# A change to a kernel

A Trainium2 kernel in Tile. Each change is traced through the code before it is run; then its result is given, and at the end why.

## The kernel

This version passes the check below.

~~~python
from collections import deque
from contextlib import ExitStack
import numpy as np
import concourse.bass as bass
import concourse.tile as tile
from concourse import mybir
from concourse.masks import make_identity
from concourse._compat import with_exitstack
F32 = mybir.dt.float32
I32 = mybir.dt.int32
AF = mybir.ActivationFunctionType
OP = mybir.AluOpType
P = 128
LN_EPS = 1e-5
RMS_EPS = 1e-6
MIN_NORM = 1e-15
MAX_ARG = float(np.float32(1 - 1e-7))
MAX_NORM = 1.0 - 0.004
SERIES_BELOW = 0.25
BANKS = 8
class Buf:
    def __init__(self, make, slot=None, bank=False):
        self.make, self.slot, self.bank = make, slot, bank
        self.ap, self.uses, self.left = None, [], 0
    def __getitem__(self, i):
        return self.tile()[i]
    def tile(self):
        if self.ap is None:
            self.ap = self.make()
        return self.ap
class Op:
    __slots__ = ("eng", "us", "run", "stream", "n", "kb", "need", "then", "bufs", "opens", "id", "way")
    def __init__(self, eng, us, run, stream, n, kb):
        self.eng, self.us, self.run, self.stream, self.n, self.kb = eng, us, run, stream, n, kb
        self.need, self.then, self.bufs, self.opens, self.id, self.way = 0, [], (), None, 0, 0.0
class Plan:
    def __init__(self, flow):
        self.flow = flow
        ops = [o for s in flow.streams for o in s]
        self.need = [o.need for o in ops]
        self.at = [0.0] * len(ops)
        self.uses = {}
        self.clock = dict.fromkeys(flow.AHEAD, 0.75)
        self.queues = [{e: deque(o for o in s if o.eng == e) for e in self.clock} for s in flow.streams]
        self.banks = [0.0] * BANKS
        self.left, self.first, self.bus, self.done = len(ops), 0, 0.0, 0.0
        self.lands = [0.0] * flow.TRANSFERS
        self.past, self.order = None, []
    def copy(self):
        c = Plan.__new__(Plan)
        c.flow, c.need, c.at, c.uses = self.flow, self.need.copy(), self.at.copy(), self.uses.copy()
        c.clock, c.banks, c.lands = self.clock.copy(), self.banks.copy(), self.lands.copy()
        c.queues = [{e: d.copy() for e, d in q.items()} if self.first <= s < self.first + 2 * self.flow.WINDOW else q
                    for s, q in enumerate(self.queues)]
        c.left, c.first, c.bus, c.done = self.left, self.first, self.bus, self.done
        c.past, c.order = (self.past, self.order), []
        return c
    def advance(self, until, rank):
        flow, need, at, clock, banks = self.flow, self.need, self.at, self.clock, self.banks
        while self.left and clock["PE"] < until:
            best = None
            for s in range(self.first, min(self.first + flow.WINDOW, len(self.queues))):
                for e, q in self.queues[s].items():
                    opened = False
                    for _, o in zip(range(flow.AHEAD[e]), q):
                        t = max(clock[e], at[o.id])
                        if o.opens is not None:
                            if opened or not banks or need[o.id]:
                                opened = True
                                continue
                            t = max(t, banks[0])
                        elif need[o.id]:
                            continue
                        elif o.kb and e != "POOL":
                            t = max(t, self.lands[0])
                        key = (t, *rank(s, o))
                        if best is None or key < best[0]:
                            best = key, o
            if best is None:
                return False
            t, o = best[0][0], best[1]
            self.queues[o.stream][o.eng].remove(o)
            self.order.append(o)
            end = t + o.us
            clock[o.eng] = end
            if o.eng == "PE":
                self.done += o.us
            if o.opens is not None:
                banks.pop(0)
            for b in o.bufs:
                n = self.uses.get(b, b.left) - 1
                self.uses[b] = n
                if not n:
                    banks.append(end + flow.hop(o.eng, "PE"))
                    banks.sort()
            if o.kb:
                self.bus = max(self.bus, end + flow.DMA[0]) + o.kb / flow.DMA[1]
                end = self.bus + flow.DMA[2]
                if o.eng != "POOL":
                    self.lands = [*self.lands[1:], end]
            for u in o.then:
                need[u.id] -= 1
                at[u.id] = max(at[u.id], end + flow.hop(o.eng, u.eng))
            self.left -= 1
            while self.first < len(self.queues) and not any(self.queues[self.first].values()):
                self.first += 1
        return True
    def bound(self):
        now = self.clock["PE"]
        end = max(now - self.done + self.flow.work, *self.clock.values())
        for q in self.queues[self.first:]:
            for d in q.values():
                if d:
                    end = max(end, max(self.at[d[0].id], now) + d[0].way)
        return end
class Flow:
    AHEAD = {"PE": 32, "DVE": 10, "ACT": 10, "POOL": 4, "SP": 2}
    HOPS = {"from PE": 0.25, "to PE": 0.3, "else": 0.1}
    DMA = (2.0, 330.0, 1.0)
    TRANSFERS = 8
    WINDOW, STRETCH, WIDTH, LAG = 4, 25.0, 8, 40.0
    def __init__(self):
        self.streams, self.slots = [], {}
    def stream(self):
        self.ops = []
        self.streams.append(self.ops)
    def op(self, eng, us, run, w=(), r=(), kb=0):
        o = Op(eng, us, run, len(self.streams) - 1, len(self.ops), kb)
        before = set()
        for accesses, writes in ((r, False), (w, True)):
            for a in accesses:
                b, part = a if isinstance(a, tuple) else (a, None)
                if not b.uses and b.slot is not None:
                    ring = self.slots.setdefault(b.slot[0], deque(maxlen=b.slot[1]))
                    if len(ring) == b.slot[1]:
                        before.update(u[0] for u in ring[0].uses)
                    ring.append(b)
                for u, p, wr in b.uses:
                    if (wr or writes) and (p is None or part is None or p == part):
                        before.add(u)
        before.discard(o)
        touched = set()
        for accesses, writes in ((r, False), (w, True)):
            for a in accesses:
                b, part = a if isinstance(a, tuple) else (a, None)
                if b.bank and not b.uses:
                    o.opens = b
                b.uses.append((o, part, writes))
                if b not in touched:
                    touched.add(b)
                    b.left += 1
        o.bufs = [b for b in touched if b.bank]
        o.need = len(before)
        for u in before:
            u.then.append(o)
        self.ops.append(o)
    def hop(self, e, to):
        if e == to:
            return 0.0
        return self.HOPS["from PE" if e == "PE" else "to PE" if to == "PE" else "else"]
    def ways(self):
        for i, o in enumerate(o for s in self.streams for o in s):
            o.id = i
        path = {}
        for ops in self.streams:
            longest = 0.0
            for o in reversed(ops):
                path[o] = o.us + max((path[u] + self.hop(o.eng, u.eng) for u in o.then if u.stream == o.stream), default=0.0)
                o.way = longest = max(longest, path[o])
        self.work = sum(o.us for ops in self.streams for o in ops if o.eng == "PE")
    def issue(self):
        self.ways()
        ranks = (lambda s, o: (s, o.n), lambda s, o: (s if o.kb else -s, o.n), lambda s, o: (self.LAG * s - o.way, s, o.n))
        plans, until = [Plan(self)], 0.0
        while any(p.left for p in plans):
            until += self.STRETCH
            found = {}
            for p in plans:
                for rank in ranks:
                    c = p.copy()
                    if c.advance(until, rank):
                        found.setdefault((round(c.bound(), 3), c.left), c)
            plans = [found[k] for k in sorted(found)[:self.WIDTH]]
        p, parts = plans[0], []
        past = (p.past, p.order)
        while past is not None:
            parts.append(past[1])
            past = past[0]
        for part in reversed(parts):
            for o in part:
                o.run()
@with_exitstack
def kernel_body(
    ctx: ExitStack,
    tc: tile.TileContext,
    x: bass.AP,
    adj: bass.AP,
    nodemask: bass.AP,
    w_msg: bass.AP,
    w_ih: bass.AP,
    w_hh: bass.AP,
    b_ih: bass.AP,
    b_hh: bass.AP,
    epsilon: bass.AP,
    w1: bass.AP,
    b1: bass.AP,
    rms_w: bass.AP,
    w2: bass.AP,
    b2: bass.AP,
    att_w: bass.AP,
    att_b: bass.AP,
    a_w: bass.AP,
    a_b: bass.AP,
    out: bass.AP,
):
    nc = tc.nc
    B, N, D = x.shape
    L = w_msg.shape[0]
    H = w1.shape[1]
    assert 2 * N == P and D == 2 * P and H % P == 0 and B % 8 == 0
    NB = 4
    G = 2 * NB
    R = NB * P
    KD = D // P
    KH = H // P
    NG = B // G
    NBLK = B // 2
    NF = 3
    HR = R // 2
    const = ctx.enter_context(tc.tile_pool(name="const", bufs=1))
    work = ctx.enter_context(tc.tile_pool(name="work", bufs=1))
    small = ctx.enter_context(tc.tile_pool(name="small", bufs=2))
    psum = ctx.enter_context(tc.tile_pool(name="psum", bufs=BANKS, space=bass.MemoryType.PSUM))
    flow = Flow()
    quads = [slice(t * N, (t + 1) * N) for t in range(2)]
    def fixed(shape, name):
        return Buf(lambda: const.tile(shape, F32, name=name))
    def bank(name):
        return Buf(lambda: psum.tile([P, 512], F32, tag="bank", name=name), bank=True)
    def bufs(tag):
        return 2 if tag == "h" else 1
    def unit(tag, s, name, shape=(P, R), bufs=1):
        t = f"{tag}{s}"
        return Buf(lambda: work.tile(list(shape), F32, tag=t, name=name, bufs=bufs), slot=(t, bufs))
    def matmul(o, lhsT, rhs, k, nk):
        nc.tensor.matmul(o, lhsT, rhs, start=(k == 0), stop=(k == nk - 1))
    def pe(n, run, w, r):
        flow.op("PE", {512: 0.86, 256: 0.435, 257: 0.44, 128: 0.23}.get(n, 0.3), run, w, r)
    def turn(run, w, r):
        flow.op("PE", 0.11, run, w, r)
    def dve(n, run, w, r):
        flow.op("DVE", 0.16 + 0.00105 * n, run, w, r)
    def act(n, run, w, r):
        flow.op("ACT", 0.27 + 0.00077 * n, run, w, r)
    def pool(us, run, w, r=()):
        flow.op("POOL", us, run, w, r)
    x_rows = x.rearrange("(g b t) n d -> g (t n) b d", b=NB, t=2)
    out_rows = out.rearrange("(g b t) n d -> g (t n) b d", b=NB, t=2)
    adj_blocks = adj.rearrange("(g b t) i j -> g t i b j", b=NB, t=2)
    edge = [fixed([P, NB, P], f"edge{s}") for s in range(NF)]
    def blocks_of(t):
        return t.rearrange("p (b d) -> p b d", d=D)
    def tiles_of(t):
        return t.rearrange("p (b n) -> p b n", n=P)
    def over(t, n):
        return t.unsqueeze(1).to_broadcast([P, n, t.shape[-1]])
    loads = {}
    def load(g):
        s = g % NF
        xt = unit("B", s, f"x_{g}", (P, NB, D))
        flow.op("SP", 0.5, lambda: nc.sync.dma_start(xt.tile(), x_rows[g]), [xt], kb=512)
        for t in range(2):
            q = quads[t]
            flow.op("SP", 0.75, lambda q=q, t=t: nc.sync.dma_start(edge[s][q, :, q], adj_blocks[g, t]),
                    [(edge[s], t)], kb=64)
        loads[g] = xt
    flow.stream()
    for s in range(NF):
        nc.vector.memset(edge[s].tile(), 0.0)
    ident_t = const.tile([P, P], F32, name="ident")
    make_identity(nc, ident_t)
    ident = Buf(lambda: ident_t)
    ones = const.tile([P, 1], F32, name="ones")
    nc.vector.memset(ones, 1.0)
    one4 = const.tile([P, NB], F32, name="one4")
    nc.vector.memset(one4, 1.0)
    p_half = const.tile([P, NB], F32, name="p_half")
    nc.vector.memset(p_half, 0.5)
    m_half = const.tile([P, NB], F32, name="m_half")
    nc.vector.memset(m_half, -0.5)
    eps2 = const.tile([P, 2, NB], F32, name="eps2")
    nc.vector.memset(eps2[:, 0, :], LN_EPS)
    nc.vector.memset(eps2[:, 1, :], 0.0)
    pow2 = const.tile([P, 2, NB], F32, name="pow2")
    nc.vector.memset(pow2[:, 0, :], -0.5)
    nc.vector.memset(pow2[:, 1, :], 0.5)
    load(0)
    def gate_w(name):
        return fixed([P, KD, D], name)
    a12, na22, w_hn = gate_w("a12"), gate_w("na22"), gate_w("w_hn")
    a11, s1, s2, s3, s4, w_in = ([gate_w(f"{n}_{l}") for l in range(L)] for n in ("a11", "s1", "s2", "s3", "s4", "w_in"))
    wattT = fixed([P, KD, D + 3], "wattT")
    NV = 3 * KD
    NC = 2 * NV + 2 * KH
    cols = fixed([P, NC], "cols")
    half_b = fixed([P, NV], "half_b")
    nm = fixed([P, NBLK], "nm")
    vecs = fixed([NC, P], "vecs")
    nmr = fixed([NBLK, P], "nmr")
    at = 0
    for v, n in ((b_ih, NV), (b_hh, NV), (b1, KH), (rms_w, KH)):
        flow.op("POOL", 0.55, lambda v=v, n=n, at=at: nc.gpsimd.dma_start(
            vecs[at:at + n, :], v.rearrange("(c p) -> c p", p=P)), [(vecs, at)], kb=3)
        at += n
    flow.op("POOL", 0.55, lambda: nc.gpsimd.dma_start(nmr.tile(), nodemask.rearrange("(k t) n -> k (t n)", t=2)),
            [nmr], kb=32)
    S = NF - 1
    raw_of = {}
    def raw_in(src, eng, tag, i, n):
        q = {"SP": nc.sync, "ACT": nc.scalar}[eng]
        raw = unit(tag, S, f"raw_{src.tensor.name}{i}", (P, n, D), bufs(tag))
        flow.op(eng, 0.6, lambda: q.dma_start(
            raw.tile(), src.rearrange("(c p) d -> p c d", p=P)[:, 4 * i:4 * i + n, :]), [raw], kb=128 * n)
        raw_of[src.tensor.name, i] = raw
    wms = []
    def wm_in(l):
        wm = unit("UVZRU"[l], S - l // 4, f"wm{l}", (P, KD, D))
        flow.op("SP", 0.6, lambda: nc.sync.dma_start(
            wm.tile(), w_msg[l].rearrange("(k p) e -> p k e", p=P)), [wm], kb=256)
        wms.append(wm)
    raw_in(w_hh, "ACT", "h", 0, 4)
    raw_in(w_ih, "ACT", "A", 0, 4)
    raw_in(w_ih, "ACT", "B", 1, 2)
    warm = const.tile([P, NB], F32, name="warm")
    flow.op("ACT", 1.5, lambda: nc.scalar.activation(warm, one4, AF.Tanh))
    ps_x = bank("ps_x")
    for i in range(16):
        pe(128, lambda i=i: nc.tensor.transpose(ps_x[:, i % 4 * P:(i % 4 + 1) * P], ident.tile(), ident.tile()), [ps_x], [ident])
    raw_in(w_hh, "SP", "h", 1, 2)
    wm_in(0)
    load(1)
    for l in range(1, L):
        wm_in(l)
    raw_in(att_w, "SP", "adjT", 0, 2)
    ps_c = bank("ps_cols")
    turn(lambda: nc.tensor.transpose(ps_c[:, :NC], vecs.tile(), ident[:NC, :NC]), [ps_c], [vecs, ident])
    dve(32, lambda: nc.vector.tensor_copy(cols.tile(), ps_c[:, :NC]), [cols], [ps_c])
    ps_n = bank("ps_nm")
    turn(lambda: nc.tensor.transpose(ps_n[:, :NBLK], nmr.tile(), ident[:NBLK, :NBLK]), [ps_n], [nmr, ident])
    dve(32, lambda: nc.vector.tensor_copy(nm.tile(), ps_n[:, :NBLK]), [nm], [ps_n])
    def halves():
        nc.vector.tensor_add(half_b[:, :2 * KD], cols[:, :2 * KD], cols[:, NV:NV + 2 * KD])
        nc.vector.tensor_copy(half_b[:, 2 * KD:], cols[:, NV + 2 * KD:2 * NV])
        nc.vector.tensor_scalar(half_b.tile(), half_b.tile(), 0.5, None, OP.mult)
    dve(300, halves, [half_b], [cols])
    def turned(src, nf, out_of):
        for i in range((nf + 3) // 4):
            n = min(4, nf - 4 * i)
            for k in range(KD):
                ps = bank("ps_w")
                raw = raw_of[src.tensor.name, i]
                for c in range(n):
                    turn(lambda ps=ps, raw=raw, c=c, k=k: nc.tensor.transpose(
                        ps[:, c * P:(c + 1) * P], raw[:, c, k * P:(k + 1) * P], ident.tile()), [ps], [raw, ident])
                out_of(i, k, ps)
    def hh_out(i, k, ps):
        if i == 0:
            dve(256, lambda: nc.vector.tensor_copy(a12[:, k, :], ps[:, :D]), [(a12, k)], [ps])
            dve(256, lambda: nc.vector.tensor_scalar(na22[:, k, :], ps[:, D:], -1.0, None, OP.mult), [(na22, k)], [ps])
        else:
            dve(256, lambda: nc.vector.tensor_copy(w_hn[:, k, :], ps[:, :D]), [(w_hn, k)], [ps])
    wihT = [unit(("agg", "y")[k], S, f"wihT{k}", (P, 3 * D)) for k in range(KD)]
    def ih_out(i, k, ps):
        n = 512 if i == 0 else D
        act(n, lambda: nc.scalar.copy(wihT[k][:, i * 512:i * 512 + n], ps[:, :n]), [(wihT[k], i)], [ps])
    turned(w_hh, 3 * KD, hh_out)
    turned(w_ih, 3 * KD, ih_out)
    for l in range(L):
        ps = bank("ps_wmT")
        for e in range(KD):
            for k in range(KD):
                turn(lambda ps=ps, e=e, k=k, l=l: nc.tensor.transpose(
                    ps[:, (e * KD + k) * P:(e * KD + k + 1) * P], wms[l][:, k, e * P:(e + 1) * P], ident.tile()),
                    [ps], [wms[l], ident])
        wmT = unit("h", S, f"wmT{l}", (P, KD, D), 2)
        dve(512, lambda ps=ps, wmT=wmT: nc.vector.tensor_copy(
            wmT.tile(), ps.tile().rearrange("p (e d) -> p e d", d=D)), [wmT], [ps])
        a21 = unit("AB"[l % 2], S, f"a21_{l}", (P, KD, D))
        for k in range(KD):
            for i, n in ((0, 2 * D), (1, D)):
                ps = bank("ps_wmih")
                for e in range(KD):
                    pe(n, lambda ps=ps, wmT=wmT, e=e, k=k, i=i, n=n: matmul(
                        ps[:, :n], wmT[:, e, k * P:(k + 1) * P], wihT[e][:, i * 512:i * 512 + n], e, KD),
                        [ps], [wmT, (wihT[e], i)])
                for dst, at in (((a11[l], 0), (a21, D)) if i == 0 else ((w_in[l], 0),)):
                    act(256, lambda ps=ps, k=k, dst=dst, at=at: nc.scalar.copy(dst[:, k, :], ps[:, at:at + D]),
                        [(dst, k)], [ps])
        def sums(e, us, l=l, a21=a21):
            v = nc.vector if e == "DVE" else nc.gpsimd
            for o, x0, x1 in ((s1[l], a21, na22), (s2[l], s1[l], a11[l]), (s3[l], a11[l], a21), (s4[l], a12, s2[l])):
                flow.op(e, us, lambda o=o, x0=x0, x1=x1: v.tensor_sub(o.tile(), x0.tile(), x1.tile()), [o], [x0, x1])
        sums("DVE", 0.7) if l == 0 else sums("POOL", 1.32)
    w1s = fixed([P, KD, H], "w1s")
    flow.op("SP", 0.6, lambda: nc.sync.dma_start(w1s.tile(), w1.rearrange("(k p) h -> p k h", p=P)), [w1s], kb=1024)
    w2s = fixed([P, KH, D], "w2s")
    flow.op("SP", 0.6, lambda: nc.sync.dma_start(w2s.tile(), w2.rearrange("(k p) d -> p k d", p=P)), [w2s], kb=1024)
    turned(att_w, KD, lambda i, k, ps: dve(256, lambda: nc.vector.tensor_copy(wattT[:, k, :D], ps[:, :D]),
                                           [(wattT, k)], [ps]))
    def everywhere(v, n, name, more=0):
        t = fixed([P, n + more], name)
        flow.op("POOL", 0.55, lambda: nc.gpsimd.dma_start(
            t[:, :n], bass.AP(tensor=v.tensor, offset=v.offset, ap=[[0, P], [1, n]])), [t], kb=n / 2)
        return t
    eps_c = everywhere(epsilon, 1, "eps_c")
    b2_r = everywhere(b2, D, "b2_r")
    wb_r = everywhere(att_b, D, "wb_r", 3)
    a_r = everywhere(a_w, 2 * D, "a_r")
    ab_c = everywhere(a_b, 1, "ab_c")
    def bih(i):
        return cols[:, i:i + 1]
    def b1c(c):
        return cols[:, 2 * NV + c:2 * NV + c + 1]
    def rmsc(c):
        return cols[:, 2 * NV + KH + c:2 * NV + KH + c + 1]
    junk_d = fixed([P, D], "junk_d")
    junk_a = fixed([P, D], "junk_a")
    pool(0.11, lambda: nc.gpsimd.memset(wattT[:, :, D:D + 1], 0.0), [(wattT, D)])
    pool(0.11, lambda: nc.gpsimd.memset(wb_r[:, D:D + 1], 1.0), [wb_r])
    for i in range(2):
        for o, k in ((wattT[:, 0, :], 0), (wattT[:, 1, :], 1), (wb_r.tile(), None)):
            src = wb_r if k is None else (wattT, k)
            dve(256, lambda o=o, i=i: nc.vector.scalar_tensor_tensor(
                junk_d.tile(), o[:, :D], 1.0, a_r[:, i * D:(i + 1) * D], OP.mult, OP.mult,
                accum_out=o[:, D + 1 + i:D + 2 + i]), [src if k is None else (wattT, (k, i))], [src, a_r])
    def group(g):
        s = g % NF
        def tiny(name, shape=(P, NB), dt=F32):
            t = f"{name}{s}"
            return Buf(lambda: small.tile(list(shape), dt, tag=t, name=f"{name}_{g}"), slot=(t, 2))
        def u(tag, name, shape=(P, R)):
            return unit(tag, s, f"{name}_{g}", shape, bufs(tag))
        def rows(tag, name):
            return u(tag, name, (P, NB, D))
        def half(n):
            return slice(n * HR, (n + 1) * HR)
        def feats_of(dst, src, n):
            ps = bank("ps_T")
            for j in range(2):
                for c in range(KD):
                    turn(lambda j=j, c=c: nc.tensor.transpose(
                        ps[:, c * HR + j * P:c * HR + (j + 1) * P], src[:, 2 * n + j, c * P:(c + 1) * P], ident.tile()),
                        [ps], [(src, 2 * n + j)])
            act(512, lambda: nc.scalar.copy(dst[:, :, half(n)], blocks_of(ps.tile())), [(dst, n)], [ps])
        def rows_of(src, n):
            ps = bank("ps_hr")
            for j in range(2):
                for c in range(KD):
                    turn(lambda j=j, c=c: nc.tensor.transpose(
                        ps[:, j * D + c * P:j * D + (c + 1) * P],
                        src[:, c, (2 * n + j) * P:(2 * n + j + 1) * P], ident.tile()), [ps], [(src, n)])
            return ps
        def aggregate(dst, src, b0, n):
            ps = bank("ps_agg")
            for j in range(2):
                for c in range(KD):
                    pe(128, lambda j=j, c=c: matmul(
                        ps[:, c * HR + j * P:c * HR + (j + 1) * P], src[:, b0 + j, c * P:(c + 1) * P],
                        ed[:, 2 * n + j, :], 0, 1), [ps], [(src, b0 + j), ed])
            act(512, lambda: nc.scalar.copy(dst[:, :, half(n)], blocks_of(ps.tile())), [(dst, n)], [ps])
            return ps
        def product(ps, w, v, first, last, r):
            for c in range(KD):
                for k in range(KD):
                    pe(256, lambda c=c, k=k: nc.tensor.matmul(
                        ps[:, c * HR:(c + 1) * HR], w[:, k, c * P:(c + 1) * P], v(k),
                        start=first and c == k == 0, stop=last and c == k == KD - 1, skip_group_check=True),
                        [ps], [w, r])
        def layer_norm(y, tag, name, norm=None):
            st, mv = tiny("st", (P, NB, 6)), tiny("mv", (P, NB, 2))
            ve, rstd = tiny("ve", (P, 2, NB)), tiny("rstd", (P, 2, NB))
            for b in range(NB):
                dve(256, lambda b=b: nc.vector.bn_stats(st[:, b, :], y[:, b, :]), [(st, b)], [(y, b)])
                dve(4, lambda b=b: nc.vector.bn_aggr(mv[:, b, :], st[:, b, :]), [(mv, b)], [(st, b)])
            m = 2 if norm else 1
            dve(4, lambda: nc.vector.tensor_tensor(
                ve[:, :m, :], over(mv[:, :, 1], m), eps2[:, :m, :], OP.add), [ve], [mv])
            pool(1.1, lambda: nc.gpsimd.tensor_tensor(rstd[:, :m, :], ve[:, :m, :], pow2[:, :m, :], OP.pow), [rstd], [ve])
            if norm:
                dve(4, lambda: nc.vector.scalar_tensor_tensor(
                    norm.tile(), rstd[:, 1, :], float(np.sqrt(D)), rstd[:, 0, :], OP.mult, OP.mult), [norm], [rstd])
            o = rows(tag, f"x_{name}")
            off = tiny("off")
            dve(4, lambda: nc.vector.scalar_tensor_tensor(
                off.tile(), mv[:, :, 0], -1.0, rstd[:, 0, :], OP.mult, OP.mult), [off], [mv, rstd])
            for b in range(NB):
                if b % 2:
                    act(300, lambda b=b: nc.scalar.activation(
                        o[:, b, :], y[:, b, :], AF.Identity, bias=off[:, b:b + 1], scale=rstd[:, 0, b:b + 1]),
                        [(o, b)], [(y, b), off, rstd])
                else:
                    dve(240, lambda b=b: nc.vector.tensor_scalar(
                        o[:, b, :], y[:, b, :], mv[:, b, 0:1], rstd[:, 0, b:b + 1], OP.subtract, OP.mult),
                        [(o, b)], [(y, b), mv, rstd])
            return o
        if g >= 2:
            load(g)
        xt = loads.pop(g)
        ed = edge[s]
        ps = bank("ps_adjT")
        for b in range(NB):
            turn(lambda ps=ps, b=b: nc.tensor.transpose(ps[:, b * P:(b + 1) * P], ed[:, b, :], ident.tile()),
                 [ps], [ed])
        adjT = u("adjT", "adjT", (P, NB, P))
        dve(512, lambda ps=ps: nc.vector.tensor_copy(adjT.tile(), tiles_of(ps.tile())), [adjT], [ps])
        for t in range(2):
            q = quads[t]
            dve(128, lambda q=q: nc.vector.tensor_scalar(ed[q, :, q], ed[q, :, q], 0.0, None, OP.not_equal),
                [(ed, t)], [(ed, t)])
        hT = u("h", "hT", (P, KD, R))
        for n in range(2):
            feats_of(hT, xt, n)
        def gated(l, h):
            agg = u("agg", f"agg{l}", (P, KD, R))
            hr = rows("B", f"hr{l}") if l else xt
            hnb = u("y", f"hnb{l}", (P, KD, R))
            def sides(n):
                if l:
                    ps = rows_of(h, n)
                    act(512, lambda: nc.scalar.copy(hr[:, 2 * n:2 * n + 2, :], blocks_of(ps.tile())),
                        [(hr, 2 * n), (hr, 2 * n + 1)], [ps])
                p_agg = aggregate(agg, hr, 2 * n, n)
                p_hn = bank("p_hn")
                product(p_hn, w_hn, lambda k: h[:, k, half(n)], True, True, (h, n))
                for c in range(KD):
                    act(300, lambda c=c: nc.scalar.activation(
                        hnb[:, c, half(n)], p_hn[:, c * HR:(c + 1) * HR], AF.Identity,
                        bias=half_b[:, 2 * KD + c:2 * KD + c + 1], scale=0.5), [(hnb, (n, c))], [p_hn, half_b])
                return p_agg
            hN = u("h", f"hT{l}", (P, KD, R))
            tA, tB = (u(i, f"t{i}_{l}", (P, 2 * KD, HR)) for i in "AB")
            t1, t2, t3, t4 = (tA, 0), (tA, 1), (tB, 0), (tB, 1)
            a = agg
            def view(t):
                return t[0][:, t[1] * KD:(t[1] + 1) * KD, :]
            def minus(o, x0, x1, r):
                dve(512, lambda: nc.vector.tensor_sub(view(o), x0(), x1()), [o], r)
            def of(t, n):
                return lambda: t[:, :, half(n)]
            def k_of(t, n):
                return lambda k: t[:, k, half(n)]
            def k_view(t):
                return lambda k: t[0][:, t[1] * KD + k, :]
            p1, pu, pv, pw = bank("p_r0"), bank("p_u"), bank("p_v"), bank("p_w")
            p_in = [bank("p_in"), bank("p_in")]
            uu, uz, uv, ur = (u(t, f"{t}_{l}", (P, KD, HR)) for t in ("ZUVR" if l % 2 else "UZVR"))
            def plus(o, ps, x):
                dve(512, lambda: nc.vector.tensor_add(o.tile(), blocks_of(ps.tile()), x.tile()), [o], [ps, x])
            def tanh_half(o, src, i, r):
                for c in range(KD):
                    act(256, lambda c=c: nc.scalar.activation(
                        o[:, c, :], src(c), AF.Tanh, bias=half_b[:, i * KD + c:i * KD + c + 1], scale=0.5),
                        [(o, c)], [r, half_b])
            def inplace(o):
                return lambda c: o[:, c, :]
            def new_n(n, t):
                dve(512, lambda: nc.vector.scalar_tensor_tensor(
                    t.tile(), t.tile(), 1.0, hnb[:, :, half(n)], OP.add, OP.mult), [t], [t, (hnb, (n, 0)), (hnb, (n, 1))])
                dve(512, lambda: nc.vector.tensor_add(t.tile(), blocks_of(p_in[n].tile()), t.tile()), [t], [t, p_in[n]])
                for c in range(KD):
                    act(256, lambda c=c: nc.scalar.activation(t[:, c, :], t[:, c, :], AF.Tanh, bias=bih(2 * KD + c)),
                        [(t, c)], [(t, c), cols])
                dve(512, lambda: nc.vector.tensor_sub(hN[:, :, half(n)], h[:, :, half(n)], t.tile()), [(hN, n)], [(h, n), t])
            def new_state(n, t, z):
                dve(512, lambda: nc.vector.scalar_tensor_tensor(
                    hN[:, :, half(n)], z.tile(), 1.0, hN[:, :, half(n)], OP.add, OP.mult), [(hN, n)], [(hN, n), z])
                dve(512, lambda: nc.vector.scalar_tensor_tensor(
                    hN[:, :, half(n)], hN[:, :, half(n)], 0.5, t.tile(), OP.mult, OP.add), [(hN, n)], [(hN, n), t])
            sides(0)
            product(p1, a11[l], k_of(a, 0), True, False, (a, 0))
            act(420, lambda: nc.scalar.copy(uu.tile(), blocks_of(p1.tile())), [uu], [p1])
            product(p_in[0], w_in[l], k_of(a, 0), True, True, (a, 0))
            product(p1, a12, k_of(h, 0), False, True, (h, 0))
            tanh_half(ur, lambda c: p1[:, c * HR:(c + 1) * HR], 0, p1)
            new_n(0, ur)
            p_a2 = sides(1)
            a2 = lambda: blocks_of(p_a2.tile())
            minus(t1, a2, of(a, 0), [p_a2, (a, 0)])
            minus(t2, of(h, 1), lambda: view(t1), [(h, 1), t1])
            minus(t3, of(h, 1), a2, [(h, 1), p_a2])
            minus(t4, lambda: view(t2), of(h, 0), [t2, (h, 0)])
            product(pu, s2[l], k_view(t2), True, True, t2)
            plus(uu, pu, uu)
            product(pv, s3[l], k_view(t3), True, False, t3)
            plus(uv, pv, uu)
            product(pw, s1[l], k_view(t1), True, False, t1)
            product(pv, na22, k_view(t4), False, True, t4)
            plus(uv, pw, uv)
            plus(uz, pv, uu)
            product(pw, s4[l], k_of(h, 1), False, True, (h, 1))
            tanh_half(uz, inplace(uz), 1, uz)
            new_state(0, ur, uz)
            tanh_half(uv, inplace(uv), 1, uv)
            plus(uu, pw, uu)
            product(p_in[1], w_in[l], k_of(a, 1), True, True, (a, 1))
            tanh_half(uu, inplace(uu), 0, uu)
            new_n(1, uu)
            new_state(1, uu, uv)
            return hN
        for l in range(L):
            hT = gated(l, hT)
        xr = rows("agg", "xr")
        flow.op("SP", 0.5, lambda: nc.sync.dma_start(xr.tile(), x_rows[g]), [xr], kb=512)
        y0 = rows("y", "y0")
        for n in range(2):
            ps = rows_of(hT, n)
            for j in range(2):
                b = 2 * n + j
                blk = g * NB + b
                dve(256, lambda ps=ps, b=b, j=j, blk=blk: nc.vector.scalar_tensor_tensor(
                    y0[:, b, :], ps[:, j * D:(j + 1) * D], nm[:, blk:blk + 1], xr[:, b, :], OP.mult, OP.add),
                    [(y0, b)], [ps, xr, nm])
        for t in range(2):
            q = quads[t]
            dve(256, lambda q=q: nc.vector.scalar_tensor_tensor(
                ed[q, :, q], ident[q, q].unsqueeze(1).to_broadcast([N, NB, N]), eps_c[q], adjT[q, :, q],
                OP.mult, OP.add), [(ed, t)], [eps_c, adjT])
        x1 = layer_norm(y0, "A", "n0")
        aggm = u("agg", "aggm", (P, KD, R))
        for n in range(2):
            aggregate(aggm, x1, 2 * n, n)
        xb = rows("y", "xb")
        pool(2.35, lambda: nc.gpsimd.tensor_tensor(xb.tile(), x1.tile(), over(b2_r.tile(), NB), OP.add), [xb], [x1, b2_r])
        hid = []
        for i, tag in enumerate(("h", "h", "B", "A")):
            t = u(tag, f"hid{i}", (P, KD, R))
            hid += [(t, 0), (t, 1)]
        sqs = u("U", "sqs")
        for c in range(KH):
            ps = bank("ps_hid")
            for k in range(KD):
                pe(512, lambda ps=ps, k=k, c=c: matmul(
                    ps.tile(), w1s[:, k, c * P:(c + 1) * P], aggm[:, k, :], k, KD), [ps], [w1s, aggm])
            hc = hid[c]
            act(512, lambda ps=ps, hc=hc, c=c: nc.scalar.activation(
                hc[0][:, hc[1], :], ps.tile(), AF.Identity, bias=b1c(c)), [hc], [ps, cols])
            sq = u("ZR"[c % 2], f"sq{c}") if c else sqs
            act(512, lambda ps=ps, sq=sq, c=c: nc.scalar.activation(sq.tile(), ps.tile(), AF.Square, bias=b1c(c)),
                [sq], [ps, cols])
            if c:
                dve(512, lambda sq=sq: nc.vector.tensor_add(sqs.tile(), sqs.tile(), sq.tile()), [sqs], [sqs, sq])
        ps = bank("ps_ss")
        for b in range(NB):
            pe(1, lambda ps=ps, b=b: matmul(ps[:, b:b + 1], sqs[:, b * P:(b + 1) * P], ones, 0, 1), [ps], [sqs])
        ms, rms = tiny("ms"), tiny("rms")
        dve(4, lambda ps=ps: nc.vector.tensor_scalar(ms.tile(), ps[:, :NB], 1.0 / H, RMS_EPS, OP.mult, OP.add),
            [ms], [ps])
        pool(1.04, lambda: nc.gpsimd.tensor_tensor(rms.tile(), ms.tile(), m_half, OP.pow), [rms], [ms])
        ps_r = bank("ps_rms")
        for b in range(NB):
            turn(lambda b=b: nc.tensor.transpose(
                ps_r[:, b * P:(b + 1) * P], rms[:, b:b + 1].to_broadcast([P, P]), ident.tile()), [ps_r], [rms])
        for c in range(KH):
            hc = hid[c]
            dve(512, lambda hc=hc, c=c: nc.vector.scalar_tensor_tensor(
                hc[0][:, hc[1], :], hc[0][:, hc[1], :], rmsc(c), ps_r.tile(), OP.mult, OP.mult), [hc], [hc, ps_r, cols])
            th = u("VZR"[c % 3], f"th{c}")
            act(512, lambda hc=hc, th=th: nc.scalar.activation(th.tile(), hc[0][:, hc[1], :], AF.Tanh, scale=0.5),
                [th], [hc])
            dve(512, lambda hc=hc, th=th: nc.vector.scalar_tensor_tensor(
                hc[0][:, hc[1], :], th.tile(), 1.0, hc[0][:, hc[1], :], OP.add, OP.mult), [hc], [hc, th])
        y1 = xb
        for h in range(NB // 2):
            ps = bank("ps_o1")
            for j in range(2):
                b = 2 * h + j
                for k in range(KH):
                    pe(256, lambda ps=ps, b=b, j=j, k=k: matmul(
                        ps[:, j * D:(j + 1) * D], hid[k][0][:, hid[k][1], b * P:(b + 1) * P], w2s[:, k, :], k, KH),
                        [ps], [hid[k], w2s])
            for j in range(2):
                b = 2 * h + j
                dve(256, lambda ps=ps, b=b, j=j: nc.vector.scalar_tensor_tensor(
                    y1[:, b, :], ps[:, j * D:(j + 1) * D], 0.5, xb[:, b, :], OP.mult, OP.add), [(y1, b)], [ps, (xb, b)])
        xn = tiny("n")
        x2 = layer_norm(y1, "A", "n1", xn)
        rn, fac, n2, ser = (tiny(t) for t in ("rn", "fac", "n2", "ser"))
        near = tiny("near", dt=I32)
        dve(4, lambda: nc.vector.scalar_tensor_tensor(xn.tile(), xn.tile(), MIN_NORM, xn.tile(), OP.max, OP.max), [xn], [xn])
        dve(4, lambda: nc.vector.reciprocal(rn.tile(), xn.tile()), [rn], [xn])
        dve(4, lambda: nc.vector.scalar_tensor_tensor(xn.tile(), xn.tile(), MAX_ARG, xn.tile(), OP.min, OP.min), [xn], [xn])
        dve(4, lambda: nc.vector.scalar_tensor_tensor(fac.tile(), xn.tile(), -1.0, one4, OP.mult, OP.add), [fac], [xn])
        dve(4, lambda: nc.vector.reciprocal(fac.tile(), fac.tile()), [fac], [fac])
        dve(4, lambda: nc.vector.scalar_tensor_tensor(fac.tile(), xn.tile(), 1.0, fac.tile(), OP.add, OP.mult),
            [fac], [xn, fac])
        act(2600, lambda: nc.scalar.activation(fac.tile(), fac.tile(), AF.Ln), [fac], [fac])
        def series():
            nc.vector.tensor_mul(n2.tile(), xn.tile(), xn.tile())
            nc.vector.scalar_tensor_tensor(ser.tile(), n2.tile(), 1.0 / 13.0, one4, OP.mult, OP.mult)
            for q in (11, 9, 7, 5, 3):
                nc.vector.scalar_tensor_tensor(ser.tile(), ser.tile(), 1.0 / q, n2.tile(), OP.add, OP.mult)
            nc.vector.tensor_add(ser.tile(), ser.tile(), one4)
            nc.vector.scalar_tensor_tensor(near.tile(), xn.tile(), SERIES_BELOW, one4, OP.is_lt, OP.mult)
        dve(1250, series, [n2, ser, near], [xn])
        dve(4, lambda: nc.vector.scalar_tensor_tensor(fac.tile(), fac.tile(), 0.5, rn.tile(), OP.mult, OP.mult),
            [fac], [fac, rn])
        dve(4, lambda: nc.vector.copy_predicated(fac.tile(), near.tile(), ser.tile()), [fac], [fac, near, ser])
        tan = rows("B", "tan")
        for b in range(NB):
            dve(200, lambda b=b: nc.vector.tensor_scalar(tan[:, b, :], x2[:, b, :], fac[:, b:b + 1], None, OP.mult),
                [(tan, b)], [(x2, b), fac])
        us = tiny("ss")
        sup = [bank("ps_sup") for _ in range(NB // 2)]
        for h in range(NB // 2):
            for j in range(2):
                b = 2 * h + j
                pe(256, lambda b=b, j=j, ps=sup[h]: matmul(
                    ps[:, j * D:(j + 1) * D], adjT[:, b, :], tan[:, b, :], 0, 1), [sup[h]], [adjT, (tan, b)])
            for j in range(2):
                b = 2 * h + j
                act(450, lambda b=b, j=j, ps=sup[h]: nc.scalar.activation(
                    junk_a.tile(), ps[:, j * D:(j + 1) * D], AF.Square, accum_out=us[:, b:b + 1]),
                    [(us, b)], [sup[h]])
        un, unb, th, urn = tiny("n"), tiny("n2"), tiny("th"), tiny("rn")
        pool(1.04, lambda: nc.gpsimd.tensor_tensor(un.tile(), us.tile(), p_half, OP.pow), [un], [us])
        dve(4, lambda: nc.vector.scalar_tensor_tensor(unb.tile(), un.tile(), MIN_NORM, un.tile(), OP.max, OP.max), [unb], [un])
        act(64, lambda: nc.scalar.activation(th.tile(), unb.tile(), AF.Tanh), [th], [unb])
        def onto_ball():
            nc.vector.tensor_mul(th.tile(), th.tile(), urn.tile())
            nc.vector.tensor_mul(un.tile(), th.tile(), un.tile())
            nc.vector.scalar_tensor_tensor(un.tile(), un.tile(), MIN_NORM, un.tile(), OP.max, OP.max)
            nc.vector.reciprocal(un.tile(), un.tile())
            nc.vector.scalar_tensor_tensor(un.tile(), un.tile(), MAX_NORM, one4, OP.mult, OP.min)
            nc.vector.tensor_mul(th.tile(), th.tile(), un.tile())
        dve(4, lambda: nc.vector.reciprocal(urn.tile(), unb.tile()), [urn], [unb])
        dve(800, onto_ball, [th, un], [th, un, urn])
        y2 = rows("y", "y2")
        for b in range(NB):
            dve(256, lambda b=b, ps=sup[b // 2]: nc.vector.scalar_tensor_tensor(
                y2[:, b, :], ps[:, (b % 2) * D:(b % 2 + 1) * D], th[:, b:b + 1], x2[:, b, :], OP.mult, OP.add),
                [(y2, b)], [sup[b // 2], th, (x2, b)])
        x3 = layer_norm(y2, "B", "n2")
        x3T = u("agg", "x3T", (P, KD, R))
        for n in range(2):
            feats_of(x3T, x3, n)
        ho = u("h", "ho", (P, NB, D + 3))
        for b in range(NB):
            ps = bank("ps_a")
            for k in range(KD):
                pe(256, lambda ps=ps, b=b, k=k: matmul(
                    ps[:, :D + 3], x3T[:, k, b * P:(b + 1) * P], wattT[:, k, :], k, KD), [ps], [(x3T, b // 2), wattT])
            dve(256, lambda ps=ps, b=b: nc.vector.tensor_add(ho[:, b, :], ps[:, :D + 3], wb_r.tile()),
                [(ho, b)], [ps, wb_r])
        ps_e = bank("ps_e")
        for b in range(NB):
            turn(lambda b=b: nc.tensor.transpose(
                ps_e[:, b * P:(b + 1) * P], ho[:, b, D + 1:D + 2].to_broadcast([P, P]), ident.tile()), [ps_e], [(ho, b)])
        lg = u("U", "lg", (P, NB, N))
        for t in range(2):
            q = quads[t]
            dve(256, lambda q=q: nc.vector.tensor_tensor(
                lg[q], tiles_of(ps_e.tile())[q, :, q], ho[q, :, D + 2].unsqueeze(2).to_broadcast([N, NB, N]), OP.add),
                [(lg, t)], [ps_e, ho])
        act(256, lambda: nc.scalar.activation(lg.tile(), lg.tile(), AF.Exp, bias=ab_c.tile()), [lg], [lg, ab_c])
        for t in range(2):
            q = quads[t]
            dve(256, lambda q=q: nc.vector.tensor_mul(ed[q, :, q], lg[q], adjT[q, :, q]), [(ed, t)], [lg, adjT])
        y3 = rows("y", "y3")
        rd = tiny("rd")
        for b in range(NB):
            ps = bank("ps_att")
            pe(257, lambda ps=ps, b=b: matmul(ps[:, :D + 1], ed[:, b, :], ho[:, b, :D + 1], 0, 1),
               [ps], [ed, (ho, b)])
            dve(4, lambda ps=ps, b=b: nc.vector.reciprocal(rd[:, b:b + 1], ps[:, D:D + 1]), [(rd, b)], [ps])
            dve(256, lambda ps=ps, b=b: nc.vector.scalar_tensor_tensor(
                y3[:, b, :], ps[:, :D], rd[:, b:b + 1], x3[:, b, :], OP.mult, OP.add),
                [(y3, b)], [ps, (rd, b), (x3, b)])
        o = layer_norm(y3, "A", "n3")
        flow.op("SP", 0.1, lambda: nc.sync.dma_start(out_rows[g], o.tile()), (), [o])
    for g in range(NG):
        flow.stream()
        group(g)
    flow.issue()
_INS = ['x', 'adj', 'nodemask', 'L0_gnn_weight', 'L0_gnn_w_ih', 'L0_gnn_w_hh', 'L0_gnn_b_ih', 'L0_gnn_b_hh',
        'L1_gnn_epsilon', 'L1_gnn_W1', 'L1_gnn_b1', 'L1_gnn_rms_weight', 'L1_gnn_W2', 'L1_gnn_b2',
        'L3_gnn_W_w', 'L3_gnn_W_b', 'L3_gnn_a_w', 'L3_gnn_a_b']
_OUTS = [((128, 64, 256), 'float32')]
def kernel(**inputs):
    import numpy as _np
    import concourse.bacc as _bacc
    import concourse.tile as _tile
    from concourse import mybir as _mybir
    from concourse.bass_utils import run_bass_kernel_spmd as _run
    nc = _bacc.Bacc("TRN2", target_bir_lowering=False, num_devices=1)
    arrays, args = {}, []
    for name in _INS:
        a = _np.ascontiguousarray(inputs[name])
        if a.ndim == 0:
            a = a.reshape(1)
        arrays[f"in_{name}_dram"] = a
        args.append(nc.dram_tensor(f"in_{name}_dram", a.shape, _mybir.dt.from_np(a.dtype), kind="ExternalInput").ap())
    for i, (shape, dtype) in enumerate(_OUTS):
        dt = _mybir.dt.from_np(_np.dtype(dtype))
        args.append(nc.dram_tensor(f"out_{i}_dram", shape, dt, kind="ExternalOutput").ap())
    with _tile.TileContext(nc) as tc:
        kernel_body(tc, *args)
    r = _run(nc, [arrays], core_ids=[0])
    got = tuple(r.results[0][f"out_{i}_dram"] for i in range(len(_OUTS)))
    return got[0]
~~~

## The check

Each version is built for the chip and then run in the instruction-level simulator with its race detector on. The run must end, and the outputs must be finite and agree with the reference within bounds. A version can fail by a data race, a semaphore race, a deadlock, NaN or inf, wrong values, a read of memory that it has not written, or a refusal by the build. The simulator fills memory that was never written with NaN and refuses most reads of bytes that still belong to an earlier tile. Tile gives a tile its slot at its first write; tiles of one tag take their slots in the order in which the code first writes them, while other ready work may be reordered; a deadlock over slots is found when the kernel is built. The race detector takes semaphore waits and drains, with what follows from them, as order. Queue order serves between TensorE's matmuls and transposes, except in the row-tile case below; on another engine it does not order a compute instruction's write after an earlier compute instruction's read, whatever the distance. It also counts as data races, when nothing orders them, two engines on one PSUM bank and 32-partition quadrant, reads included; two matmuls from different row tiles of one tiling mode into one bank and quadrant; and two Pool instructions in which different Q7 cores both read or both write the same 16 partitions, the cores being counted from each operand's start partition. A wait on an engine's compute instruction covers its earlier compute instructions. Most reads of SBUF or PSUM bytes last written under another tensor's name are refused, padding included.

## Change 1, to the kernel above

~~~diff
--- before.py
+++ after.py
@@ -119,8 +119,9 @@
     DMA = (2.0, 330.0, 1.0)
     TRANSFERS = 8
     WINDOW, STRETCH, WIDTH, LAG = 4, 25.0, 8, 40.0
-    def __init__(self):
-        self.streams, self.slots = [], {}
+    BEHIND = mybir.DependencyInfo(mybir.DependencyClass.NoSync, mybir.DependencyReason.DATA)
+    def __init__(self, tc):
+        self.tc, self.streams, self.slots = tc, [], {}
     def stream(self):
         self.ops = []
         self.streams.append(self.ops)
@@ -186,9 +187,14 @@
         while past is not None:
             parts.append(past[1])
             past = past[0]
+        last = {}
         for part in reversed(parts):
             for o in part:
-                o.run()
+                made = o.run()
+                for i in made if isinstance(made, list) else [made]:
+                    if o.eng in last:
+                        self.tc.add_manual_dep(i.ins, last[o.eng].ins.name, self.BEHIND, reason="the plan's order")
+                    last[o.eng] = i
 @with_exitstack
 def kernel_body(
     ctx: ExitStack,
@@ -231,7 +237,7 @@
     work = ctx.enter_context(tc.tile_pool(name="work", bufs=1))
     small = ctx.enter_context(tc.tile_pool(name="small", bufs=2))
     psum = ctx.enter_context(tc.tile_pool(name="psum", bufs=BANKS, space=bass.MemoryType.PSUM))
-    flow = Flow()
+    flow = Flow(tc)
     quads = [slice(t * N, (t + 1) * N) for t in range(2)]
     def fixed(shape, name):
         return Buf(lambda: const.tile(shape, F32, name=name))
@@ -243,7 +249,7 @@
         t = f"{tag}{s}"
         return Buf(lambda: work.tile(list(shape), F32, tag=t, name=name, bufs=bufs), slot=(t, bufs))
     def matmul(o, lhsT, rhs, k, nk):
-        nc.tensor.matmul(o, lhsT, rhs, start=(k == 0), stop=(k == nk - 1))
+        return nc.tensor.matmul(o, lhsT, rhs, start=(k == 0), stop=(k == nk - 1))
     def pe(n, run, w, r):
         flow.op("PE", {512: 0.86, 256: 0.435, 257: 0.44, 128: 0.23}.get(n, 0.3), run, w, r)
     def turn(run, w, r):
@@ -349,9 +355,9 @@
     turn(lambda: nc.tensor.transpose(ps_n[:, :NBLK], nmr.tile(), ident[:NBLK, :NBLK]), [ps_n], [nmr, ident])
     dve(32, lambda: nc.vector.tensor_copy(nm.tile(), ps_n[:, :NBLK]), [nm], [ps_n])
     def halves():
-        nc.vector.tensor_add(half_b[:, :2 * KD], cols[:, :2 * KD], cols[:, NV:NV + 2 * KD])
-        nc.vector.tensor_copy(half_b[:, 2 * KD:], cols[:, NV + 2 * KD:2 * NV])
-        nc.vector.tensor_scalar(half_b.tile(), half_b.tile(), 0.5, None, OP.mult)
+        return [nc.vector.tensor_add(half_b[:, :2 * KD], cols[:, :2 * KD], cols[:, NV:NV + 2 * KD]),
+                nc.vector.tensor_copy(half_b[:, 2 * KD:], cols[:, NV + 2 * KD:2 * NV]),
+                nc.vector.tensor_scalar(half_b.tile(), half_b.tile(), 0.5, None, OP.mult)]
     dve(300, halves, [half_b], [cols])
     def turned(src, nf, out_of):
         for i in range((nf + 3) // 4):
@@ -695,12 +701,14 @@
             [fac], [xn, fac])
         act(2600, lambda: nc.scalar.activation(fac.tile(), fac.tile(), AF.Ln), [fac], [fac])
         def series():
-            nc.vector.tensor_mul(n2.tile(), xn.tile(), xn.tile())
-            nc.vector.scalar_tensor_tensor(ser.tile(), n2.tile(), 1.0 / 13.0, one4, OP.mult, OP.mult)
-            for q in (11, 9, 7, 5, 3):
-                nc.vector.scalar_tensor_tensor(ser.tile(), ser.tile(), 1.0 / q, n2.tile(), OP.add, OP.mult)
-            nc.vector.tensor_add(ser.tile(), ser.tile(), one4)
-            nc.vector.scalar_tensor_tensor(near.tile(), xn.tile(), SERIES_BELOW, one4, OP.is_lt, OP.mult)
+            v = nc.vector
+            return [
+                v.tensor_mul(n2.tile(), xn.tile(), xn.tile()),
+                v.scalar_tensor_tensor(ser.tile(), n2.tile(), 1.0 / 13.0, one4, OP.mult, OP.mult),
+                *(v.scalar_tensor_tensor(ser.tile(), ser.tile(), 1.0 / q, n2.tile(), OP.add, OP.mult)
+                  for q in (11, 9, 7, 5, 3)),
+                v.tensor_add(ser.tile(), ser.tile(), one4),
+                v.scalar_tensor_tensor(near.tile(), xn.tile(), SERIES_BELOW, one4, OP.is_lt, OP.mult)]
         dve(1250, series, [n2, ser, near], [xn])
         dve(4, lambda: nc.vector.scalar_tensor_tensor(fac.tile(), fac.tile(), 0.5, rn.tile(), OP.mult, OP.mult),
             [fac], [fac, rn])
@@ -726,12 +734,14 @@
         dve(4, lambda: nc.vector.scalar_tensor_tensor(unb.tile(), un.tile(), MIN_NORM, un.tile(), OP.max, OP.max), [unb], [un])
         act(64, lambda: nc.scalar.activation(th.tile(), unb.tile(), AF.Tanh), [th], [unb])
         def onto_ball():
-            nc.vector.tensor_mul(th.tile(), th.tile(), urn.tile())
-            nc.vector.tensor_mul(un.tile(), th.tile(), un.tile())
-            nc.vector.scalar_tensor_tensor(un.tile(), un.tile(), MIN_NORM, un.tile(), OP.max, OP.max)
-            nc.vector.reciprocal(un.tile(), un.tile())
-            nc.vector.scalar_tensor_tensor(un.tile(), un.tile(), MAX_NORM, one4, OP.mult, OP.min)
-            nc.vector.tensor_mul(th.tile(), th.tile(), un.tile())
+            v = nc.vector
+            return [
+                v.tensor_mul(th.tile(), th.tile(), urn.tile()),
+                v.tensor_mul(un.tile(), th.tile(), un.tile()),
+                v.scalar_tensor_tensor(un.tile(), un.tile(), MIN_NORM, un.tile(), OP.max, OP.max),
+                v.reciprocal(un.tile(), un.tile()),
+                v.scalar_tensor_tensor(un.tile(), un.tile(), MAX_NORM, one4, OP.mult, OP.min),
+                v.tensor_mul(th.tile(), th.tile(), un.tile())]
         dve(4, lambda: nc.vector.reciprocal(urn.tile(), unb.tile()), [urn], [unb])
         dve(800, onto_ball, [th, un], [th, un, urn])
         y2 = rows("y", "y2")
~~~

### Trace

1. The diff, hunk by hunk.
- `Flow`: adds `BEHIND`, a `NoSync`/`DATA` dependency record; `__init__` stores `tc`.
- `issue`: keeps what `o.run()` returns, and adds an edge from each instruction to the previous one with the same `o.eng` (PE, DVE, ACT, POOL, SP). No tile, tag, bank or shape changes.
- `flow = Flow(tc)`.
- `matmul` now returns its instruction.
- `halves`, `series`, `onto_ball`: the same instructions, returned as lists; they touch `half_b`, `n2`, `ser`, `near`, `th`, `un`.

2. Does every op hand back an instruction, or does `i.ins` meet `None`?
- PE: `pe(...)` lambdas call `matmul` (now `return nc.tensor.matmul(...)`), `nc.tensor.matmul` directly in `product`, or `nc.tensor.transpose`. All are expression lambdas.
- DVE: expression lambdas, plus the three functions `halves`, `series`, `onto_ball`, each now with `return [...]`.
- ACT: `nc.scalar.copy`, `nc.scalar.activation`, and `q.dma_start` in `raw_in`.
- POOL: `dma_start`, `memset`, `tensor_tensor`, and `v.tensor_sub` in `sums`.
- SP: `nc.sync.dma_start` lambdas.
- `hh_out`, `ih_out` and the `turned` callback are not ops; they call `dve`/`act` with lambdas at planning time.
No `run` is a statement-bodied function lacking a return. The builders' return types are not printed; the code uses `.ins` for all of them alike.

3. Is the arithmetic in the rewritten functions unchanged? A list literal evaluates left to right. In `series`, the starred generator is expanded in place: `q` = 11, 9, 7, 5, 3, after the `1.0 / 13.0` line and before `v.tensor_add(ser.tile(), ser.tile(), one4)`. Nine instructions result: 1 + 1 + 5 + 1 + 1. `onto_ball` has six, in the old order, and `halves` three, with the `0.5` scaling last. Operands are identical, so values do not move.

4. Is the direction of the edge right? The call is `add_manual_dep(i.ins, last[o.eng].ins.name, ...)`, with the form `(from_inst, to_inst.name, info, reason)`. The new instruction is given as an object and the earlier one by name, which reads as "new depends on earlier", the same sense as an `issue_after` edge that runs from each later instruction to the named earlier one. First trips on PE: the first `ps_x` transpose finds no `last["PE"]` and gets no edge; the second gets an edge to the first; the sixteenth to the fifteenth. On DVE within `halves`: the add, the copy behind the add, the scale behind the copy. The final SP op, `dma_start(out_rows[g], ...)`, sits behind the prior SP DMA. Every edge points to an instruction traced earlier.

5. Does `o.eng` match the engine that really runs the instruction? `sums` picks `nc.vector if e == "DVE" else nc.gpsimd` and passes the same `e` to `flow.op`. `raw_in` picks `q` from `{"SP": nc.sync, "ACT": nc.scalar}[eng]`. `everywhere` and the `vecs` loads use `nc.gpsimd` under "POOL". No `nc.any` appears. Each no-sync edge thus links two instructions of one queue, where order alone can honour it.

6. Can the edges form a cycle with the data dependencies? Tile derives read/write dependencies from the access history in trace order, so those edges also point backwards in the trace. The manual edges point backwards too. The union is acyclic. The memsets and `make_identity` traced before `flow.issue()` are outside the chain and precede everything in it.

7. Can pinned queue order produce a slot deadlock? The danger: instruction X, first write of a new tile, waits for a slot whose release needs instruction Y, traced later and now held behind X. Before the change Tile could reorder Y ahead. For `work` and `small` tiles, `op` contains
`if len(ring) == b.slot[1]: before.update(u[0] for u in ring[0].uses)`,
so the first access waits, in the plan, for the uses of the earlier tenant recorded up to then. A use written in the code after the new tenant's first write would escape this, so the tags are run by hand.

8. Tag "h", 2 slots, L = 4 (`"UVZRU"[l]` with l = 0..3). `hT`, `hT0` fill both; `hT1` takes the slot of `hT`, last read in layer 0's `new_n(1, uu)`. `hT2` follows `hT0`, `hT3` follows `hT1`. `hid0` and `hid1` follow the states of the last two layers, the second of them last read by `rows_of(hT, n)` for `y0`. `ho` follows `hid0`, last read in `ps_o1`. Each earlier tenant is finished in code before the successor's first write.

9. Single-slot tags. "B": `xt` or `hr` is last read in `sides(1)`; `tB` is first written by `minus(t3, ...)` afterwards. Later `hid2`, `tan`, `x3` follow in sequence, and `x3` comes after the `ps_sup` matmuls that read `tan`. "A": `tA`, `x1`, then `hid3`, whose first write comes after the `xb` op reads `x1`; `x2` follows the `ps_o1` reads; `o` follows `y2`. "agg": `agg`, `xr`, `aggm`, `x3T`. "y": `hnb`, `y0`, `xb`/`y1`, `y2`, `y3`. "U": `uu` or `uz` in each layer, then `sqs`, then `lg`. "Z"/"R": each `sq{c}` is added into `sqs` in its own trip; each `th{c}` is consumed in its own trip. `tiny("n")`: `xn` and `un` use two slots. Setup: `wmT0` and `wmT1` replace `raw_w_hh0` and `raw_w_hh1` after `turned(w_hh, ...)`; `a21_0` and `a21_1` replace the `w_ih` raws after `turned(w_ih, ...)`. Group g = 2 takes set S = 2 in a later stream, when all setup uses are recorded. `load(1)` uses "B1". The plan's order is therefore feasible for SBUF slots.

10. PSUM, tag "bank", 8 slots. The plan skips an opening op under `if opened or not banks or need[o.id]`, pops one entry on opening, and appends one when `n` reaches 0 at the bank's last use. So at any opening in the trace, at most 7 other banks are live, and the release of a free one depends only on instructions traced earlier. Tile takes a slot from the free pool at first write. With each queue pinned, the earliest unexecuted instruction in trace order always has its predecessors done and a slot obtainable, since later PE openings cannot overtake it. `ps_x`, written 16 times and never read, frees at its last write. No bank cycle arises.

11. Are waits lost? A concern is that a `NoSync` edge lands on a pair that already has a synchronised read-after-write, for example in `onto_ball`, `v.reciprocal(un.tile(), un.tile())` directly behind the write of `un`. The Trainium skill, "VectorE: DVE Perf Modes", states that a same-engine read-after-write between consecutive instructions needs a semaphore. The diff adds an edge beside those from the access history; all tile accesses remain as traced. DMA pairs are similar: the Trainium skill, "DMA: Bandwidth & Descriptors", states that one queue does not order completion, and the real dependencies (such as `edge[s]` reload after the `ps_att` reads) still come from tile tracking. How the builder merges two edges on one pair is not printed.

12. Values under the new order. In `product`, `start=first and c == k == 0` needs that matmul first in its bank; those matmuls now form an explicit PE chain in plan order, and `op` orders writes to one `ps`. `junk_a` and `junk_d` writes stay tracked as writes to one tile.

13. Weighing. No printed line yields a certain fault. The riskiest effect is a first write held at the head of a pinned queue while its slot is taken; `before.update(u[0] for u in ring[0].uses)` and `if opened or not banks or need[o.id]` close it. Residual risk lies in an error from the builder over `.ins` or the edge's form, then a weakened same-engine wait. The forecast is that the version passes.

Verdict before the run: it passes the check (chance of passing: 82 in 100).

### Result

The version deadlocked.

~~~text
DeadlockException: Deadlock detected!
Tile hnb0_13_12141 (needed by I-12142, InstActivation from kernel.py::542) is waiting for a slot of tag 'y1' of pool 'work' (bufs=1); all of that tag's slots are held by y3_10_12042.
If the tiles on a line above must be live at the same time, raise bufs= for their tag or give some of them another tag.
  line 815, in kernel: with _tile.TileContext(nc) as tc:
~~~

## Trying a fix

The message says that I-12142, an activation, needs hnb0_13 while y3_10 holds the one slot of tag y1; both groups use set 1. In `op`, the branch `if not b.uses and b.slot is not None` hands the earlier tenant's uses only to the first declared op. The four hnb activations write separate parts `(n, c)`, so the other three wait for neither y3_10 nor the first. The plan can therefore open hnb0_13 before y3_10's last reads. Such a read, likely an Identity activation of the last `layer_norm`, is then pinned behind I-12142 by `self.tc.add_manual_dep(...)`; earlier Tile could move it ahead. Step 7 missed this. Every op of a tenant must wait. Repairing `op` also covers the other tiles written in parts, with the predecessor remembered once although `hr` names two parts in one op.

~~~diff
--- before.py
+++ after.py
@@ -22,5 +22,5 @@
     def __init__(self, make, slot=None, bank=False):
         self.make, self.slot, self.bank = make, slot, bank
-        self.ap, self.uses, self.left = None, [], 0
+        self.ap, self.uses, self.left, self.after = None, [], 0, None
     def __getitem__(self, i):
         return self.tile()[i]
@@ -132,9 +132,11 @@
             for a in accesses:
                 b, part = a if isinstance(a, tuple) else (a, None)
-                if not b.uses and b.slot is not None:
+                if b.slot is not None and b.after is None:
+                    b.after = []
                     ring = self.slots.setdefault(b.slot[0], deque(maxlen=b.slot[1]))
                     if len(ring) == b.slot[1]:
-                        before.update(u[0] for u in ring[0].uses)
+                        b.after = [u[0] for u in ring[0].uses]
                     ring.append(b)
+                before.update(b.after or ())
                 for u, p, wr in b.uses:
                     if (wr or writes) and (p is None or part is None or p == part):
~~~

Every op on a slotted tile now follows all recorded uses of its predecessor, so a pinned first write has its slot's release behind it in the trace. Banks carry no parts, so their opening op already comes first. The new edges point to earlier declared ops and form no cycle. They may keep a PSUM bank occupied longer and leave the planner without a candidate, but the uses awaited mostly need no new bank. A fault of the manual edges hidden until now remains possible. Chance of passing: 83 in 100.

The patched version passed the check.

The run confirms that the change passes once the planner respects the slot's hand-over; it does not name the reader that was held, and the patched version was not run on a chip. The patch cures the fault and keeps the pinned order. Edges on the writes alone would suffice, since reads already follow the writes of their parts, so the extra read edges are redundant. `op` serves all slotted tiles, and no other place needs mending.

## Why change 1 failed

The deciding rule is Tile's slot rule, which the message reports at work: a first write needs a free slot, and the slot frees only after all accesses of the old tenant. Queue edges close a cycle when one of those accesses is held behind that write, later in the same queue or through other queues that wait for it. The passing kernel had the same planner lines, but without the chain Tile could move such an access ahead of the held write.

On a chip. The build stops while the instructions are being ordered, so no program exists and nothing reaches a chip.

The trace in hindsight. Step 7 posed the right danger and closed it too early: "so the first access waits, in the plan, for the uses of the earlier tenant". It took the first access in the code for the first in the plan, and looked only for late uses of the old tenant. The line `elif need[o.id]: continue` lets a part that waits for nothing overtake one that does.

Step 9 listed "y" in code order and never examined the hand-over from `y3` to the `hnb` of a later group. Its "The plan's order is therefore feasible for SBUF slots" is false. Step 10's "always has its predecessors done and a slot obtainable" fails for SBUF tiles written in parts, though its account of the banks agrees with the code. Step 13 repeats step 7's error. Step 8's "L = 4" has no printed support: the shape of `w_msg` is not shown, and `"UVZRU"[l]` with `S - l // 4` provides for l = 4 as well. The count of nine in step 3 is right.

The patched version gives each op on a slotted tile the wait that step 7 credited to the plan.

To carry over. When a change pins each engine's queue to a planner's order, check that every write the planner could issue first to a reused slot waits for the previous tenant's accesses. For tiles written in independent parts, that means each part, including across the hand-over from one group to the next user of the tag.
